# A change to a kernel

A Trainium2 kernel in raw Bass. Each change is traced through the code before it is run; then its result is given, and at the end why.

## The inputs

From the reference program:

~~~python
kernel_name = 'mk_adaln_d1_jaxref_r8_2bd802'
~~~

The reference program's inputs, by name, type and shape:

~~~text
L0_attn_x: float32 [8, 512, 128]
L0_attn_Wqkv: float32 [384, 128]
L0_attn_bqkv: float32 [384]
L0_attn_Wout: float32 [128, 128]
L0_attn_bout: float32 [128]
L0_attn_gamma: float32 [128]
L0_attn_beta: float32 [128]
L0_ffn_ln1_w: float32 [128]
L0_ffn_ln1_b: float32 [128]
L0_ffn_w_qkv: float32 [128, 384]
L0_ffn_w_proj: float32 [128, 128]
L0_ffn_ln2_w: float32 [128]
L0_ffn_ln2_b: float32 [128]
L0_ffn_gate_w: float32 [128, 8]
L0_ffn_gate_b: float32 [8]
L0_ffn_w1: float32 [8, 128, 512]
L0_ffn_w2: float32 [8, 512, 128]
L0_c: float32 [8, 128]
L0_wmod: float32 [128, 768]
~~~

## The kernel

This version passes the check below. Parts that the changes do not touch are left out, as marked.

~~~python
import concourse.bass as bass
from concourse import mybir
from contextlib import ExitStack
F32 = mybir.dt.float32
BF16 = mybir.dt.bfloat16
I32 = mybir.dt.int32
U32 = mybir.dt.uint32
ALU = mybir.AluOpType
ACT = mybir.ActivationFunctionType
AX = mybir.AxisListType.X
P = 128
B = 8
# ... lines 13 to 15 left out
E = D // H
C = L // P
T = B * C
# ... lines 19 to 22 left out
G = 4
GH = H // G
VW = 32
S = H // 2
KR = 6 * E
# ... lines 28 to 32 left out
LIN_HALF = [(p // GH) % 2 for p in range(H)]
LIN_SLOT = [GH * (p // (2 * GH)) + p % GH for p in range(H)]
# ... lines 35 to 43 left out
def adaln_kernel(nc, x, wqkv, bqkv, wout, bout, gamma, beta, ln1_w, ln1_b, w_qkv, w_proj,
# ... lines 45 to 52 left out
    with top:
        def sb(name, shape, dt=F32, ctx=top):
            return ctx.enter_context(nc.sbuf_tensor(name, shape, dt))
        k.bank = [top.enter_context(nc.psum_tensor(f"bank{i}", [P, 4 * P], F32)) for i in range(4)]
        k.pair = [top.enter_context(nc.psum_tensor(f"pair{i}", [P, 8 * P], F32)) for i in range(2)]
# ... lines 58 to 62 left out
        k.qs = [sb(f"q_stack{i}", [P, S, L], BF16) for i in range(2)]
        k.ks = [sb(f"k_stack{i}", [P, 2, S, L], BF16) for i in range(2)]
# ... lines 65 to 101 left out
def setup_phase(nc, k):
    with ExitStack() as ctx:
        def sb(name, shape, dt=F32):
            return ctx.enter_context(nc.sbuf_tensor(name, shape, dt))
        def sem(name):
            return ctx.enter_context(nc.semaphore(name))
# ... lines 108 to 121 left out
        mraw = sb("mraw", [P, B, 4 * D])
        sgn = sb("sgn", [P, 2, B * D])
        mag = sb("mag", [P, 2, B * D])
        zero = sb("zero", [P, D])
        s_w = sem("weights_in")
        s_x = sem("x_in")
        s_v = sem("vector_step")
        s_e = sem("silu_exp")
        s_t = sem("transposed")
        s_m = sem("modulation_ready")
        s_me = sem("modulation_copied")
        s_z = sem("zero_ready")
        s_zd = sem("zeros_written")
        def row(ap, n):
            return ap.rearrange("(o d) -> o d", o=1).to_broadcast([P, n])
        loads = [
            (k.cst[:], k.consts),
            (c_raw[:], k.c_in),
            (wm[:], k.wmod),
            (wo_raw[:], k.wout),
            (ws_raw[:], k.w_qkv),
            (k.gatew[:], k.gate_w),
            (gamma_r[:], row(k.gamma, D)),
            (beta_r[:], row(k.beta, D)),
            (bv_raw[:], row(k.bqkv[2 * D:3 * D], D)),
            (k.BO, row(k.bout, D)),
            (k.L2W, row(k.ln2_w, D)),
            (k.L2B, row(k.ln2_b, D)),
            (k.gateb[:], row(k.gate_b, NE)),
            (k.lnw[:, 0:1], k.ln1_w.rearrange("(d o) -> d o", o=1)),
            (k.lnw[:, 1:2], k.ln1_b.rearrange("(d o) -> d o", o=1)),
        ]
        for z in range(2):
            for half in range(2):
                rows_of = k.wqkv[z * D:(z + 1) * D, :].rearrange("(s h e) d -> h e s d", h=2, e=E)
                bias_of = k.bqkv[z * D:(z + 1) * D].rearrange("(s h e o) -> h e s o", h=2, e=E, o=1)
                loads.append((wl_raw[64 * half:64 * half + 64, z, :], rows_of[half]))
                loads.append((k.bq2[64 * half:64 * half + 64, z:z + 1], bias_of[half]))
        for p in range(0, H, GH):
            vrows = k.wqkv[2 * D:3 * D, :].rearrange("(j h e) d -> h j e d", h=2, e=E)
            loads.append((wl_raw[E * p:E * (p + GH), 2, :], vrows[LIN_HALF[p], LIN_SLOT[p]:LIN_SLOT[p] + GH]))
            for half in range(2):
                prow = k.w_proj.rearrange("(j h e) d -> h j e d", h=2, e=E)
                q = p + 2 * half
                loads.append((k.wproj[E * q:E * (q + 2), :], prow[half, SOFT_SLOT[q]:SOFT_SLOT[q] + 2]))
        NL = len(loads)
        with nc.Block() as block:
            @block.sync
            def _(sp):
                with nc.allow_non_contiguous_dma("columns of biases"):
                    for dst, src in loads:
                        sp.dma_start(dst, src).then_inc(s_w, 16)
                xv = k.x.rearrange("b (c p) d -> p (b c) d", p=P)
                for i in range(4):
                    sp.dma_start(k.tiles(k.x_all[:], T)[:, i * C * 2:(i + 1) * C * 2, :],
                                 xv[:, i * C * 2:(i + 1) * C * 2, :]).then_inc(s_x, 16)
                sp.wait_ge(s_z, 1)
                sp.dma_start(k.xs_dram.rearrange("(j p) d -> p j d", p=P), k.rep(zero[:], MT)).then_inc(s_zd, 16)
                sp.wait_ge(s_x, 64)
                sp.wait_ge(s_zd, 16)
            @block.gpsimd
            def _(pool):
                pool.memset(zero[:], 0.0).then_inc(s_z, 1)
# ... lines 185 to 190 stand in the diff
                act.activation(c_exp[:], c_raw[:], ACT.Exp, scale=-1.0).then_inc(s_e, 1)
                for b in range(B):
                    act.wait_ge(s_m, b + 2)
                    act.activation(mraw[:, b, :], k.bank[b % 2][:], ACT.Copy).then_inc(s_me, 1)
            @block.tensor
            def _(pe):
# ... lines 197 to 206 stand in the diff
                last.then_inc(s_m, 1)
                for b in range(B):
                    if b >= 2:
                        pe.wait_ge(s_me, b - 1)
                    pe.matmul(k.bank[b % 2][:], ctb[:, b, :], wm[:, 2 * D:NM * D],
                              start=True, stop=True).then_inc(s_m, 1)
            @block.vector
            def _(dve):
                step = [0]
                def done(ins):
                    step[0] += 1
                    ins.then_inc(s_v, 1)
                def after(n=None):
                    dve.wait_ge(s_v, step[0] if n is None else n)
# ... lines 221 to 229 stand in the diff
                done(dve.reciprocal(c_rec[:], c_exp[:]))
                after()
                done(dve.tensor_tensor(c_silu[:], c_raw[:], c_rec[:], ALU.mult))
                dve.wait_ge(s_w, 16 * NL)
                for half in range(2):
                    for dst, src in ((wo_pos[:], wo_raw[:]), (k.BV, bv_raw[:])):
                        done(dve.tensor_copy(
                            dst.rearrange("p (a h f) -> p a h f", a=2, h=2)[:, :, half, :].rearrange("p a (j e) -> p a j e", e=E),
                            src.rearrange("p (a j h e) -> p a j h e", a=2, h=2, e=E)[:, :, :, half, :]))
                dve.wait_ge(s_t, 5)
                done(dve.tensor_copy(k.wlt[:], k.bank[0][:, 0:3 * P]))
                done(dve.tensor_copy(k.woutt[:], k.bank[0][:, 3 * P:4 * P]))
                done(dve.tensor_copy(k.identb[:], k.ident))
                dve.wait_ge(s_w, 16 * NL)
                done(dve.tensor_scalar(k.bq2[:, 2:4], k.bq2[:, 0:2], FEAT_EPS, None, ALU.add))
                done(dve.tensor_copy(ct[:], k.bank[1][:, 0:B]))
                after()
                done(dve.tensor_copy(ctb[:, 0:4, :], ct[:, 0:4].unsqueeze(2).to_broadcast([P, 4, P])))
                done(dve.tensor_copy(ctb[:, 4:8, :], ct[:, 4:8].unsqueeze(2).to_broadcast([P, 4, P])))
                for z in range(2):
                    for half in range(2):
                        done(dve.tensor_copy(
                            k.wsm[:, z * D + 64 * half:z * D + 64 * half + 64].rearrange("p (e s) -> p s e", e=E),
                            ws_raw[:, z * D:(z + 1) * D].rearrange("p (s h e) -> p s h e", h=2, e=E)[:, :, half, :]))
                for half in range(2):
                    done(dve.tensor_copy(
                        k.wsm[:, 2 * D:3 * D].rearrange("p (g h j e) -> p g h j e", g=G, h=2, e=E)[:, :, half],
                        ws_raw[:, 2 * D:3 * D].rearrange("p (g j h e) -> p g j h e", g=G, h=2, e=E)[:, :, :, half, :]))
                dve.wait_ge(s_m, 1)
                done(dve.tensor_copy(k.sat[:], k.bank[2][:, 0:B]))
                done(dve.tensor_scalar(k.ca1t[:], k.bank[2][:, B:2 * B], 1.0, None, ALU.add))
                dve.wait_ge(s_me, B)
                for i, j in enumerate((0, 3)):
                    g = mraw[:, :, j * D:(j + 1) * D]
                    sg = sgn[:, i, :].rearrange("p (b d) -> p b d", b=B)
                    mg = mag[:, i, :].rearrange("p (b d) -> p b d", b=B)
                    done(dve.tensor_scalar(sg, g, 0.0, 2.0, ALU.is_ge, ALU.mult))
                    after()
                    done(dve.tensor_scalar(sg, sg, -1.0, None, ALU.add))
                    after()
                    done(dve.tensor_tensor(mg, g, sg, ALU.mult))
                    after()
                    done(dve.tensor_scalar(mg, mg, 0.25, None, ALU.max))
                    after()
                    if i == 0:
                        done(dve.tensor_tensor(mg, mg, sg, ALU.mult))
                        after()
                        done(dve.tensor_tensor(k.tiles(k.mod4[:, 0:B * D], B), mg, k.rep(gamma_r[:], B), ALU.mult))
                        done(dve.tensor_tensor(k.tiles(k.mod4[:, B * D:2 * B * D], B), mg, k.rep(beta_r[:], B), ALU.mult))
                    else:
                        done(dve.tensor_tensor(k.tiles(k.gb_all[:], B), mg, sg, ALU.mult))
                done(dve.tensor_scalar(k.tiles(k.mod4[:, 2 * B * D:3 * B * D], B), mraw[:, :, 2 * D:3 * D], 1.0, None, ALU.add))
                done(dve.tensor_copy(k.tiles(k.mod4[:, 3 * B * D:4 * B * D], B), mraw[:, :, D:2 * D]))
                after()
U4 = 4
def part(parts, u, z, i):
    return parts[:, (6 * u + 3 * z + i) * L:(6 * u + 3 * z + i + 1) * L]
def store_parts(sp, k, parts, it, u, s_p3, s_ps):
    sp.wait_ge(s_p3, it * 2 * U4 + 2 * u + 4)
    sp.dma_start(k.parts_dram[bass.ds(it * U4 + u, 1)].rearrange("b z p l -> p (b z) l"),
                 k.tiles(parts[:, u * 6 * L:(u + 1) * 6 * L], 6)).then_inc(s_ps[u], 16)
STACK_LOADS = [(side, half, i) for i in range(3) for side in range(2) for half in range(2)]
N_STACK = len(STACK_LOADS) * 16
def load_stack(sp, k, u, b, side, half, i):
    rows, first = 3 - i, (0, 3, 5)[i]
    r = 64 * half + E * first
    dst = (k.ks[u][r:r + E * rows, half] if side else k.qs[u][r:r + E * rows]).rearrange("p s l -> p (s l)")
    src = k.parts_dram[bass.ds(b, 1)].rearrange("b (z i) (h e s) l -> z i h (b e) (s l)", z=2, h=2, e=E)[side]
    src = src[0:rows, half] if side else src[i:i + 1, half].to_broadcast([rows, E, S * L])
    sp.dma_start(dst, src).then_inc(k.s_stk[u], 16)
def norm_stats(dve, k, st, mv, ve, src, n, s_st, s_mv, s_ve, base_st, base_mv):
# ... lines 301 to 308 left out
    dve.tensor_scalar(ve[:], mv[:, :, 1], LN_EPS, None, ALU.add).then_inc(s_ve, 1)
def linear_prepare(nc, k):
    N = U4 * C
    with ExitStack() as ctx:
        def sb(name, shape, dt=F32):
            return ctx.enter_context(nc.sbuf_tensor(name, shape, dt))
        def sem(name):
            return ctx.enter_context(nc.semaphore(name))
# ... lines 317 to 331 left out
        s_v, s_vc, s_kt, s_kc = sem("a_v"), sem("a_v_copied"), sem("a_k_transposed"), sem("a_k_copied")
        s_ps = [sem(f"a_parts_stored{u}") for u in range(U4)]
        with nc.Block() as block:
# ... lines 335 to 348 left out
            def _(dve):
                with dve.Fori(0, B // U4) as it:
# ... lines 351 to 359 left out
                    def features(u):
                        for z in range(2):
# ... lines 362 to 364 left out
                            dve.tensor_scalar(rl[:, z, :], k.bank[4 + 2 * (u % 2) + z][:], k.bq2[:, 2 + z:3 + z],
                                              FEAT_EPS, ALU.add, ALU.max).then_inc(s_rl, 1)
                        for z in range(2):
# ... lines 368 to 375 left out
                            dve.scalar_tensor_tensor(f, ex[:, z, :], 1.0, rl[:, z, :],
                                                     ALU.min, ALU.add).then_inc(s_ph, 1)
# ... lines 378 to 388 left out
                    for u in range(U4):
                        dve.wait_ge(s_v, it * U4 + u + 1)
                        dve.tensor_tensor(k.tiles(k.v_all[:, bass.ds(it * (N * D) + u * C * D, C * D)], C),
                                          k.tiles(k.bank[u][:], C), k.rep(k.BV, C), ALU.add).then_inc(s_vc, 1)
# ... lines 393 to 408 left out
            def _(act):
                with act.Fori(0, B // U4) as it:
# ... lines 411 to 415 left out
                    def features(u):
# ... lines 417 to 420 left out
                        for z in range(2):
# ... lines 422 to 426 left out
                            act.activation(part(parts, u, z, 0),
                                           f, ACT.Copy).then_inc(s_p1, 1)
                        for z in range(2):
                            n = 2 * u + z
                            act.wait_ge(s_r1, it * 2 * U4 + n + 1)
                            act.activation(part(parts, u, z, 1),
                                           r1[:, z, :], ACT.Copy).then_inc(s_p2, 1)
                    for u in range(U4):
                        features(u)
                    for u in range(U4):
                        act.wait_ge(s_kt, it * U4 + u + 2)
                        act.activation(k.h_all[:, bass.ds(it * (N * D) + u * C * D, C * D)], k.bank[u][:],
                                       ACT.Copy).then_inc(s_kc, 1)
            @block.tensor
            def _(pe):
                pe.sem_inc(s_tr, 1)
                pe.sem_inc(s_kt, 1)
                with pe.Fori(0, B // U4) as it:
# ... lines 445 to 459 left out
                    for u in range(U4):
# ... lines 461 to 465 left out
                        last.then_inc(s_v, 1)
# ... lines 467 to 475 left out
def linear_attend(nc, k):
    with ExitStack() as ctx:
        def sb(name, shape, dt=F32):
            return ctx.enter_context(nc.sbuf_tensor(name, shape, dt))
        def sem(name):
            return ctx.enter_context(nc.semaphore(name))
        qs, ks = k.qs, k.ks
        kt = [sb(f"b_kt{i}", [P, C * D]) for i in range(2)]
# ... lines 484 to 486 left out
        nt = sb("b_nt", [P, 2, G * P])
        den = sb("b_den", [P, 2, H])
        on = sb("b_on", [P, 2, D])
# ... lines 490 to 499 left out
        NU = C * G
        EPS = FEAT_EPS * E ** 0.5
        with nc.Block() as block:
# ... lines 503 to 525 left out
            def _(pe):
                pe.sem_inc(s_fin, 2)
                with pe.Fori(0, B // 2) as it:
                    for u in range(2):
# ... lines 530 to 541 left out
                        def products(n):
                            c, g = n // G, n % G
                            pe.wait_ge(s_am, b * NU + n + 1)
                            for j in range(GH):
                                half, slot = LIN_HALF[GH * g + j], LIN_SLOT[GH * g + j]
                                last = pe.matmul(b_at[n % 2][:, j * P:(j + 1) * P],
                                                 ks[u][:, half, slot, c * P:(c + 1) * P],
                                                 qs[u][:, slot, c * P:(c + 1) * P],
                                                 start=True, stop=True)
                            last.then_inc(s_at, 1)
                        def numerators(n):
                            c, g = n // G, n % G
# ... lines 554 to 569 left out
                        def turn(c):
                            pe.wait_ge(s_nt, b * C + c + 3)
                            pe.wait_ge(s_on, b * C + c + 1)
                            for g in range(G):
                                last = pe.transpose(b_tr[:, g * P:(g + 1) * P], nt[:, c % 2, g * P:(g + 1) * P], k.ident)
# ... lines 575 to 586 left out
                        for n in range(NU):
# ... lines 588 to 590 left out
                            c, g = n // G, n % G
# ... lines 592 to 604 left out
            def _(dve):
# ... lines 606 to 610 left out
                with dve.Fori(0, B) as b:
# ... lines 612 to 623 left out
                    def normalise(c):
                        dve.wait_ge(s_tr, b * C + c + 1)
                        heads = b_tr[:].rearrange("p (h w) -> p h w", h=H)
                        dve.tensor_scalar(den[:, c % 2, :], heads[:, :, E], EPS, None, ALU.add).then_inc(s_de, 1)
# ... lines 628 to 635 left out
                    for n in range(NU):
                        masked(n)
                        if n >= G and n % G == 2:
                            normalise(n // G - 1)
                    normalise(C - 1)
                    dve.wait_ge(s_y, b * C + C)
                    dve.tensor_tensor(k.tiles(k.v_all[:, bass.ds(b * (C * D), C * D)], C), k.tiles(b_y[:], C),
                                      k.rep(k.BO, C), ALU.add).then_inc(s_yc, 1)
            @block.scalar
            def _(act):
                act.sem_inc(s_nt, 2)
                act.sem_inc(s_oc, 1)
                with act.Fori(0, B) as b:
                    def numerators_out(c):
                        act.wait_ge(s_nm, b * NU + (c + 1) * G)
                        act.wait_ge(s_tr, b * C + c - 1) if c >= 2 else None
                        act.activation(nt[:, c % 2, :], b_nm[c % 2][:], ACT.Copy).then_inc(s_nt, 1)
                    def output_out(c):
                        act.wait_ge(s_oT, b * C + c + 1)
                        act.activation(ot[:, c % 2, :], b_ot[:, 0:P], ACT.Copy).then_inc(s_oc, 1)
                    for c in range(C):
                        numerators_out(c)
# ... lines 658 to 660 left out
def softmax_prepare(nc, k):
    N = U4 * C
    with ExitStack() as ctx:
        def sb(name, shape, dt=F32):
            return ctx.enter_context(nc.sbuf_tensor(name, shape, dt))
        def sem(name):
            return ctx.enter_context(nc.semaphore(name))
# ... lines 668 to 677 left out
        s_z, s_t1, s_ln, s_xn = sem("c_x_shifted"), sem("c_scaled"), sem("c_layernorms"), sem("c_normed")
        s_tr, s_ht, s_pj = sem("c_transposed"), sem("c_h_ready"), sem("c_projected")
        s_p1, s_r1, s_p2, s_p3 = sem("c_part1"), sem("c_rest1"), sem("c_part2"), sem("c_part3")
        s_v, s_vc = sem("c_v"), sem("c_v_copied")
        s_ps = [sem(f"c_parts_stored{u}") for u in range(U4)]
        with nc.Block() as block:
# ... lines 684 to 699 left out
            def _(dve):
                with dve.Fori(0, B // U4) as it:
                    for m, (src, dst, gain) in enumerate(((k.v_all, k.x_all, k.G_OF), (k.x_all, k.h_all, k.CB_OF))):
# ... lines 703 to 710 left out
                        if m == 0:
                            dve.wait_ge(s_z, it * U4 + U4)
                        for i in range(N):
                            shift = (tile_at(k.x_all, it, i) if m == 0 else
                                     k.mod4[:, bass.ds(it * (U4 * D) + k.SB_OF + (i // C) * D, D)])
                            dve.scalar_tensor_tensor(tile_at(dst, it, i), tmp[:, i * D:(i + 1) * D], rs[:, m, i:i + 1],
                                                     shift, ALU.mult, ALU.add).then_inc(s_ln, 1)
# ... lines 718 to 733 left out
            def _(pool):
                pool.sem_inc(s_p3, 2)
                with pool.Fori(0, B // U4) as it:
                    for u in range(U4):
                        xu = k.tiles(k.x_all[:, bass.ds(it * (N * D) + u * C * D, C * D)], C)
                        pool.tensor_tensor(xu, xu, k.mod4[:, bass.ds(it * (U4 * D) + k.B_OF + u * D, D)]
                                           .unsqueeze(1).to_broadcast([P, C, D]), ALU.add).then_inc(s_z, 1)
# ... lines 741 to 751 left out
            def _(act):
                act.sem_inc(s_vc, 1)
                with act.Fori(0, B // U4) as it:
# ... lines 755 to 757 left out
                                       bias=k.lnw[:, 1:2], scale=k.lnw[:, 0:1]).then_inc(s_ht, 1)
                    for u in range(U4):
                        for z in range(2):
                            act.wait_ge(s_pj, it * 2 * U4 + 2 * u + z + 1)
                            if z == 0:
                                act.wait_ge(s_ps[u], it * 16 + 16)
                            act.activation(part(parts, u, z, 0),
                                           k.bank[4 + 2 * (u % 2) + z][:], ACT.Copy).then_inc(s_p1, 1)
                        for z in range(2):
                            act.wait_ge(s_r1, it * 2 * U4 + 2 * u + z + 1)
                            act.activation(part(parts, u, z, 1),
                                           r1[:, z, :], ACT.Copy).then_inc(s_p2, 1)
                        act.wait_ge(s_v, it * U4 + u + 1)
                        act.activation(k.v_all[:, bass.ds(it * (N * D) + u * C * D, C * D)], k.bank[u][:],
                                       ACT.Copy).then_inc(s_vc, 1)
            @block.tensor
            def _(pe):
                with pe.Fori(0, B // U4) as it:
                    for u in range(U4):
                        if u == 0:
                            pe.wait_ge(s_vc, it * U4 + 1)
                        pe.wait_ge(s_xn, it * N + (u + 1) * C)
                        for c in range(C):
                            i = u * C + c
                            last = pe.transpose(k.bank[u][:, c * P:(c + 1) * P], xn[:, i * D:(i + 1) * D], k.ident)
                        last.then_inc(s_tr, 1)
                    for u in range(U4):
                        pe.wait_ge(s_ht, it * U4 + u + 1)
                        if u >= 2:
                            pe.wait_ge(s_r1, it * 2 * U4 + 2 * (u - 1))
                        for z in range(2):
                            pe.matmul(k.bank[4 + 2 * (u % 2) + z][:], k.wsm[:, z * D:(z + 1) * D],
                                      ht[:, u * L:(u + 1) * L], start=True, stop=True).then_inc(s_pj, 1)
                        for c in range(C):
                            last = pe.matmul(k.bank[u][:, c * P:(c + 1) * P], ht[:, u * L + c * P:u * L + (c + 1) * P],
                                             k.wsm[:, 2 * D:3 * D], start=True, stop=True)
                        last.then_inc(s_v, 1)
def wait(eng, sem, value):
    if isinstance(value, int) and value <= 0:
        return
    eng.wait_ge(sem, value)
def paired(eng, body):
    body(0, True, False)
    with eng.Fori(1, B // 2 - 1) as it:
        body(it, False, False)
    body(B // 2 - 1, False, True)
def softmax_attend(nc, k):
    with ExitStack() as ctx:
        def sb(name, shape, dt=F32):
            return ctx.enter_context(nc.sbuf_tensor(name, shape, dt))
        def sem(name):
            return ctx.enter_context(nc.semaphore(name))
        qs, ks = k.qs, k.ks
        vp = [sb(f"d_vp{i}", [P, C, H, VW]) for i in range(2)]
        mx = sb("d_mx", [P, 2, 4 * C])
        mneg = sb("d_mneg", [P, 2, 4 * C], BF16)
        mt = sb("d_mt", [4 * C, 2, P], BF16)
        den = sb("d_den", [P, 2, H])
        on = sb("d_on", [P, 2, D])
        ot = sb("d_ot", [P, 2, D])
        nt = k.fq_all[:].rearrange("p (u g q) -> p u g q", u=2, g=G)
        pt = k.mod4[:].rearrange("p (r x f) -> p r x f", r=2, x=2)
        s_init, s_vp = sem("d_init"), sem("d_values")
# ... lines 821 to 826 stand in the diff
        b_m, b_num, b_misc, b_s = [k.bank[0], k.bank[1]], k.bank[2], k.bank[3], k.pair
        NG = 2 * G
        SCALE = E ** -0.5
        with nc.Block() as block:
            @block.sync
            def _(sp):
                def rows(i, n):
                    wait(sp, s_mc, n + 1)
                    u, g = (i // G) % 2, i % G
                    for half in range(2):
                        r = 64 * half + KR
                        sp.dma_start(qs[u][r:r + 1, 2 * g:2 * g + 2, :], mt[8 * half:8 * half + 8, i % 2, :]).then_inc(s_row[i % 2], 16)
                def body(it, first, last):
                    for i in range(NG):
                        n = it * NG + i
                        u, g = i // G, i % G
# ... lines 843 to 848 stand in the diff
                            rows(i + 1, n + 1)
                rows(0, 0)
                paired(sp, body)
            @block.gpsimd
            def _(pool):
                for u in range(2):
                    pool.memset(vp[u][:], 0.0).then_inc(s_init, 1)
                wait(pool, s_init, 2)
                for u in range(2):
                    pool.memset(vp[u][:, :, :, E:E + 1], 1.0).then_inc(s_init, 1)
                def body(it, first, last):
                    for u in range(2):
                        b = it * 2 + u
                        wait(pool, s_pv, (b - 1) * (G * C))
                        for c in range(C):
                            pool.tensor_copy(vp[u][:, c, :, 0:E],
                                             k.v_all[:, bass.ds(b * (C * D) + c * D, D)].rearrange("p (h e) -> p h e", h=H)
                                             ).then_inc(s_vp, 1)
                paired(pool, body)
            @block.tensor
            def _(pe):
                def max_scores(i, n, x):
# ... lines 871 to 880 stand in the diff
                    wait(pe, s_fh, n - 1 - G)
                    pe.transpose(b_misc[0:4 * C, 0:P // 2].bitcast(BF16), mneg[:, i % 2, :], k.identb[:]).then_inc(s_mt, 1)
                def scores(i, n, kt, x):
                    u, g = i // G, i % G
                    if kt == 0 and x == 0:
                        wait(pe, s_row[i % 2], (n - i % 2) * 16 + 32)
                    wait(pe, s_e, n * 8 + 2 * kt + x - 1)
                    for half in range(2):
                        slot = 2 * g + x
                        last = pe.matmul(b_s[x][:, half * L:(half + 1) * L], ks[u][:, half, slot, kt * P:(kt + 1) * P],
# ... lines 891 to 897 stand in the diff
                        if g == 0:
                            wait(pe, s_vp, n * 1 + C)
                    for q in range(GH):
                        last = pe.matmul(b_num[VW * q:VW * (q + 1), :], vp[u][:, kt, GH * g + q, :],
                                         pt[:, kt % 2, q % 2, (q // 2) * L:(q // 2 + 1) * L],
                                         start=(kt == 0), stop=(kt == C - 1), tile_position=(0, VW * q),
                                         skip_group_check=True)
                    last.then_inc(s_pv, 1)
                def finish(i, n, step, turns):
                    u, c = (i // G + 1) % 2, i % G
                    f = n - G
                    if step == 0:
                        wait(pe, s_ne, n - c)
                        wait(pe, s_fh, f)
                        if turns:
                            wait(pe, s_mc, n + 2)
                        for g in range(G):
                            last = pe.transpose(b_misc[:, g * P:(g + 1) * P], nt[:, u, g, c * P:(c + 1) * P], k.ident)
                        last.then_inc(s_ft, 1)
                    elif step == 1:
                        wait(pe, s_fo, f + 1)
                        pe.transpose(b_misc[:, 0:P], on[:, c % 2, :], k.ident).then_inc(s_fb, 1)
                    else:
                        wait(pe, s_fe, f + 1)
                        pe.matmul(b_misc[:, 0:P], ot[:, c % 2, :], k.wproj[:], start=True, stop=True).then_inc(s_fp, 1)
                def body(it, first, last):
                    for i in range(NG):
                        n = it * NG + i
# ... lines 926 to 954 stand in the diff
            @block.vector
            def _(dve):
                def maximum(i, n, x):
                    qt, jj, half = x // 4, x // 2 % 2, x % 2
                    col = half * 8 + jj * 4 + qt
                    wait(dve, s_m, n * 16 + x + 1)
                    dve.reduce_max(mx[:, i % 2, col:col + 1], b_m[x % 2][:], AX).then_inc(s_mr, 1)
                def negate(i, n):
                    wait(dve, s_mr, n * 16 + 16)
                    wait(dve, s_mt, n - 1)
                    dve.tensor_scalar(mneg[:, i % 2, :], mx[:, i % 2, :], -1.0, None, ALU.mult).then_inc(s_mn, 1)
                def maxima_out(i, n):
                    wait(dve, s_mt, n + 1)
                    wait(dve, s_row[i % 2], (n - i % 2) * 16)
                    dve.tensor_copy(mt[:, i % 2, :], b_misc[0:4 * C, 0:P // 2].bitcast(BF16)).then_inc(s_mc, 1)
                def normalise(i, n):
                    c, f = i % G, n - G
                    heads = b_misc[:].rearrange("p (h w) -> p h w", h=H)
                    wait(dve, s_ft, f + 1)
                    dve.tensor_copy(den[:, c % 2, :], heads[:, :, E]).then_inc(s_fd, 1)
                    wait(dve, s_fd, f + 1)
                    dve.reciprocal(den[:, c % 2, :], den[:, c % 2, :]).then_inc(s_fr, 1)
                    wait(dve, s_fr, f + 1)
                    dve.tensor_tensor(on[:, c % 2, :].rearrange("p (h e) -> p h e", h=H), heads[:, :, 0:E],
                                      den[:, c % 2, :].unsqueeze(2).to_broadcast([P, H, E]), ALU.mult).then_inc(s_fo, 1)
                def add(i, n):
                    f = n - G
                    wait(dve, s_fp, f + 1)
                    y = k.h_all[:, bass.ds(f * D, D)]
                    dve.tensor_tensor(y, y, b_misc[:, 0:P], ALU.add).then_inc(s_fh, 1)
                def body(it, first, last):
                    for i in range(NG):
                        n = it * NG + i
                        ahead = not (last and i + 2 >= NG)
                        behind = not (first and i < G)
                        for kt in range(C):
# ... lines 991 to 1002 stand in the diff
                        if ahead:
                            negate(i + 2, n + 2)
                for n in range(2):
                    for x in range(16):
                        maximum(n, n, x)
# ... lines 1008 to 1013 stand in the diff
            @block.scalar
            def _(act):
                def probs(i, n, kt, x):
                    wait(act, s_s, n * 8 + 2 * kt + x + 1)
                    if x == 0:
                        wait(act, s_pv, n * C + kt - 1)
                    act.activation(pt[:, kt % 2, x, :], b_s[x][:], ACT.Exp, scale=SCALE).then_inc(s_e, 1)
                def output_out(i, n):
                    wait(act, s_fb, n - G + 1)
# ... lines 1023 to 1029 stand in the diff
                        for kt in range(C):
                            probs(i, n, kt, 0)
# ... lines 1032 to 1039 stand in the diff
    with ExitStack() as ctx:
        def sb(name, shape, dt=F32):
            return ctx.enter_context(nc.sbuf_tensor(name, shape, dt))
        k.logits = sb("e_logits", [P, T * NE])
        k.slot_u = sb("e_slot_u", [P, T], U32)
        k.expert_i = sb("e_expert_i", [P, MT], I32)
        k.w1_all = sb("e_w1", [P, NE * HID])
        k.w2_all = sb("e_w2", [P, NE * HID])
        gate(nc, k)
        sort_tokens(nc, k)
        run_experts(nc, k)
        add_experts(nc, k)
def gate(nc, k):
    N = U4 * C
    with ExitStack() as ctx:
        def sb(name, shape, dt=F32):
            return ctx.enter_context(nc.sbuf_tensor(name, shape, dt))
        def sem(name):
            return ctx.enter_context(nc.semaphore(name))
        st = sb("e_st", [P, N, 6])
        mv = sb("e_mv", [P, N, 2])
        ve = sb("e_ve", [P, N])
        rs = sb("e_rs", [P, N])
        xn = sb("e_xn", [P, N * D])
        tmp = sb("e_tmp", [P, N * D])
        ht = sb("e_ht", [P, U4 * L])
        s_w = sem("e_weights_in")
        s_st, s_mv, s_ve, s_rs = sem("e_stats"), sem("e_means"), sem("e_variances"), sem("e_rstd")
        s_t1, s_xn, s_cp = sem("e_scaled"), sem("e_normed"), sem("e_normed_copied")
        s_tr, s_ht, s_gl, s_lg = sem("e_transposed"), sem("e_transposed_out"), sem("e_gate_products"), sem("e_logits_out")
        with nc.Block() as block:
            @block.sync
            def _(sp):
                for e in range(NE):
                    sp.dma_start(k.w1_all[:, e * HID:(e + 1) * HID], k.w1[e]).then_inc(s_w, 16)
                    sp.dma_start(k.w2_all[:, e * HID:(e + 1) * HID].rearrange("p (c d) -> p c d", c=HC),
                                 k.w2[e].rearrange("(c p) d -> p c d", p=P)).then_inc(s_w, 16)
                sp.wait_ge(s_w, 16 * 2 * NE)
            @block.vector
            def _(dve):
                with dve.Fori(0, B // U4) as it:
                    norm_stats(dve, k, st, mv, ve, lambda i: k.h_all[:, bass.ds(it * (N * D) + i * D, D)], N,
                               s_st, s_mv, s_ve, it * N, it * N)
                    for i in range(N):
                        dve.scalar_tensor_tensor(tmp[:, i * D:(i + 1) * D], k.h_all[:, bass.ds(it * (N * D) + i * D, D)],
                                                 mv[:, i, 0:1], k.L2W, ALU.subtract, ALU.mult).then_inc(s_t1, 1)
                    dve.wait_ge(s_rs, it + 1)
                    dve.wait_ge(s_t1, it * N + N)
                    for i in range(N):
                        dve.scalar_tensor_tensor(xn[:, i * D:(i + 1) * D], tmp[:, i * D:(i + 1) * D],
                                                 rs[:, i:i + 1], k.L2B, ALU.mult, ALU.add).then_inc(s_xn, 1)
                    for u in range(U4):
                        dve.wait_ge(s_gl, it * U4 + u + 1)
                        dve.tensor_tensor(k.tiles(k.logits[:, bass.ds((it * N + u * C) * NE, C * NE)], C),
                                          k.tiles(k.bank[4 + u][:, 0:C * NE], C), k.rep(k.gateb[:], C),
                                          ALU.add).then_inc(s_lg, 1)
                    dve.wait_ge(s_cp, it * U4 + U4)
            @block.gpsimd
            def _(pool):
                with pool.Fori(0, B // U4) as it:
                    pool.wait_ge(s_ve, it + 1)
                    pool.tensor_tensor(rs[:], ve[:], k.halfneg[:], ALU.pow).then_inc(s_rs, 1)
            @block.scalar
            def _(act):
                with act.Fori(0, B // U4) as it:
                    for u in range(U4):
                        act.wait_ge(s_tr, it * U4 + u + 1)
                        act.activation(ht[:, u * L:(u + 1) * L], k.bank[u][:], ACT.Copy).then_inc(s_ht, 1)
                        act.activation(k.fq_all[:, bass.ds(it * (N * D) + u * C * D, C * D)],
                                       xn[:, u * C * D:(u + 1) * C * D], ACT.Copy).then_inc(s_cp, 1)
# ... lines 1110 to 1125 left out
def sort_tokens(nc, k):
    with ExitStack() as ctx:
        def sb(name, shape, dt=F32):
            return ctx.enter_context(nc.sbuf_tensor(name, shape, dt))
        def sem(name):
            return ctx.enter_context(nc.semaphore(name))
# ... lines 1132 to 1141 left out
        slot = sb("f_slot", [P, T])
        past = sb("f_past", [P, MT, NE])
        expert = sb("f_expert", [P, MT])
        s_oh, s_pr, s_v, s_slot, s_out = (sem("f_onehot_ready"), sem("f_products"), sem("f_vector_step"),
# ... lines 1146 to 1153 left out
        with nc.Block() as block:
            @block.vector
            def _(dve):
                step = [0]
                def done(ins):
                    step[0] += 1
                    ins.then_inc(s_v, 1)
                def after():
                    dve.wait_ge(s_v, step[0])
                def running_sums(src, bufs, n, width):
                    d, i = 1, 0
                    while d < n:
                        dst, w = bufs[i % 2], d * width
                        done(dve.tensor_tensor(dst[:, w:], src[:, w:], src[:, :(n - d) * width], ALU.add))
# ... lines 1168 to 1196 left out
                done(dve.tensor_tensor(flat(row[:]), flat(row[:]), sums, ALU.add))
                after()
                done(dve.tensor_tensor(row[:], row[:], k.rep(base[:], T), ALU.add))
# ... lines 1200 to 1202 left out
                done(dve.reduce_sum(slot[:], row[:], AX))
                after()
                dve.tensor_copy(k.slot_u[:], slot[:]).then_inc(s_slot, 1)
# ... lines 1206 to 1227 left out
def run_experts(nc, k):
    with ExitStack() as ctx:
        def sb(name, shape, dt=F32):
            return ctx.enter_context(nc.sbuf_tensor(name, shape, dt))
        def sem(name):
            return ctx.enter_context(nc.semaphore(name))
# ... lines 1234 to 1257 left out
        with nc.Block() as block:
            @block.sync
            def _(sp):
                def load(it, j, u, first, last):
# ... lines 1262 to 1265 left out
            def _(pe):
# ... lines 1267 to 1285 left out
                def body(it, j, u, first, last):
# ... lines 1287 to 1289 left out
                    if not (first and u == 0):
# ... lines 1291 to 1295 left out
            def _(dve):
# ... lines 1297 to 1300 left out
                def body(it, j, u, first, last):
# ... lines 1302 to 1306 left out
                    if not (first and u < 2):
# ... lines 1308 to 1312 left out
            def _(act):
# ... lines 1314 to 1316 left out
                def body(it, j, u, first, last):
                    wait(act, s_up, j + 1)
                    act.activation(hid[u][:], b_up[u][:], ACT.Gelu_apprx_tanh).then_inc(s_g, 1)
                    if not (first and u < 2):
# ... lines 1321 to 1328 left out
def add_experts(nc, k):
    with ExitStack() as ctx:
        def sem(name):
            return ctx.enter_context(nc.semaphore(name))
        s_g = [sem(f"h_gathered{b}") for b in range(B)]
        s_y, s_m, s_o, s_out = sem("h_summed"), sem("h_gated"), sem("h_ready"), sem("h_stored")
        with nc.Block() as block:
# ... lines 1336 to 1342 left out
            def _(dve):
                for b in range(B):
# ... lines 1345 to 1347 left out
                    dve.tensor_tensor(m, m, k.tiles(k.h_all[:, cols], C), ALU.add).then_inc(s_y, 1)
# ... lines 1349 to 1351 left out
                    dve.tensor_tensor(m, m, k.tiles(k.x_all[:, cols], C), ALU.add).then_inc(s_o, 1)
# ... lines 1353 to 1393 left out
~~~

## The check

Each version is built for the chip and then run in the instruction-level simulator with its race detector on. The run must end, and the outputs must be finite and agree with the reference within bounds. A version can fail by a data race, a semaphore race, a deadlock, NaN or inf, wrong values, a read of memory that it has not written, or a refusal by the build. The simulator fills memory that was never written with NaN and refuses most reads of bytes that still belong to an earlier tile.

## Change 1, to the kernel above

~~~diff
--- before.py
+++ after.py
@@ -185,6 +185,9 @@
                 pool.memset(k.halfneg[:], -0.5)
                 for u in range(2):
                     pool.memset(k.qs[u][:], 0.0)
+                pool.wait_ge(s_v, 2)
+                pool.memset(k.ks[1][32:64, 0], 1.0)
+                pool.memset(k.ks[1][96:128, 1], 1.0)
             @block.scalar
             def _(act):
                 act.wait_ge(s_w, 16 * NL)
@@ -197,10 +200,10 @@
                 pe.wait_ge(s_w, 16 * NL)
                 for z in range(3):
                     pe.transpose(k.bank[0][:, z * P:(z + 1) * P], wl_raw[:, z, :], k.ident).then_inc(s_t, 1)
-                pe.wait_ge(s_v, 13)
+                pe.wait_ge(s_v, 11)
                 pe.transpose(k.bank[0][:, 3 * P:4 * P], wo_pos[:], k.ident).then_inc(s_t, 1)
                 pe.transpose(k.bank[1][:, 0:B], c_silu[:], k.ident[0:B, 0:B]).then_inc(s_t, 1)
-                pe.wait_ge(s_v, 20)
+                pe.wait_ge(s_v, 18)
                 for j in range(2):
                     last = pe.matmul(k.bank[2][:, j * B:(j + 1) * B], wm[:, j * D:(j + 1) * D], ct[:],
                                      start=True, stop=True)
@@ -221,9 +224,8 @@
                 for u in range(2):
                     done(dve.memset(k.ks[u][:], 0.0))
                 after()
-                for u in range(2):
-                    for half in range(2):
-                        done(dve.memset(k.ks[u][64 * half + 32:64 * half + 64, half], 1.0))
+                done(dve.memset(k.ks[0][32:64, 0], 1.0))
+                done(dve.memset(k.ks[0][96:128, 1], 1.0))
                 dve.wait_ge(s_e, 1)
                 done(dve.tensor_scalar(c_exp[:], c_exp[:], 1.0, None, ALU.add))
                 after()
@@ -821,6 +823,7 @@
         s_m, s_mr, s_mn, s_mt, s_mc = (sem("d_max_scores"), sem("d_maxima"), sem("d_negated"),
                                        sem("d_maxima_turned"), sem("d_maxima_copied"))
         s_row = [sem(f"d_maxima_rows{i}") for i in range(2)]
+        s_zero = [sem(f"d_rows_cleared{i}") for i in range(2)]
         s_s, s_e, s_pv, s_ne = sem("d_scores"), sem("d_probs"), sem("d_values_summed"), sem("d_numerators_out")
         s_ft, s_fd, s_fr, s_fo = sem("d_turned"), sem("d_denominators"), sem("d_reciprocals"), sem("d_normalised")
         s_fb, s_fe, s_fp, s_fh = sem("d_turned_back"), sem("d_output_copied"), sem("d_projected"), sem("d_y_ready")
@@ -843,6 +846,9 @@
                         if g < 2 and not (last and u == 1):
                             if g == 0:
                                 wait(sp, s_pv, n * C)
+                                for half in range(2):
+                                    r = 64 * half + KR
+                                    sp.dma_start(qs[1 - u][r:r + 1, :, :], qs[1 - u][r + 1:r + 2, :, :]).then_inc(s_zero[1 - u], 16)
                             for load in STACK_LOADS[6 * g:6 * g + 6]:
                                 load_stack(sp, k, 1 - u, it * 2 + u + 1, *load)
                         if not (last and i == NG - 1):
@@ -871,10 +877,11 @@
                     u, g = (i // G) % 2, i % G
                     if g == 0 and x == 0:
                         wait(pe, k.s_stk[u], (n - i) * (N_STACK // NG) + (i // NG + 1 + B // 2) * N_STACK)
+                        wait(pe, s_zero[u], (n - i) * (32 // NG) + (i // NG + u) * 32)
                     qt, jj, half = x // 4, x // 2 % 2, x % 2
-                    r, slot = 64 * half, 2 * g + jj
+                    slot = 2 * g + jj
                     wait(pe, s_mr, n * 16 + x - 1)
-                    pe.matmul(b_m[x % 2][:], qs[u][r:r + KR, slot, qt * P:(qt + 1) * P], ks[u][r:r + KR, half, slot, :],
+                    pe.matmul(b_m[x % 2][:], qs[u][:, slot, qt * P:(qt + 1) * P], ks[u][:, half, slot, :],
                               start=True, stop=True).then_inc(s_m, 1)
                 def turn_maxima(i, n):
                     wait(pe, s_mn, n + 1)
@@ -891,7 +898,7 @@
                                          qs[u][:, slot, :], start=True, stop=True)
                     last.then_inc(s_s, 1)
                 def values(i, n, kt):
-                    u, g = i // G, i % G
+                    u, g = (i // G) % 2, i % G
                     wait(pe, s_e, n * 8 + 2 * kt + 2)
                     if kt == 0:
                         wait(pe, s_ne, n)
@@ -926,29 +933,28 @@
                         ahead = not (last and i + 2 >= NG)
                         behind = not (first and i < G)
                         for kt in range(C):
-                            scores(i, n, kt, 0)
+                            for x in range(2):
+                                if ahead:
+                                    max_scores(i + 2, n + 2, 4 * kt + x)
+                                scores(i, n, kt, x)
                             if ahead:
-                                max_scores(i + 2, n + 2, 4 * kt)
-                            scores(i, n, kt, 1)
-                            if ahead:
-                                max_scores(i + 2, n + 2, 4 * kt + 1)
+                                max_scores(i + 2, n + 2, 4 * kt + 2)
+                                max_scores(i + 2, n + 2, 4 * kt + 3)
                             if kt == 0 and not (last and i + 1 >= NG):
                                 turn_maxima(i + 1, n + 1)
                             if kt and behind:
                                 finish(i, n, kt - 1, not (last and i == NG - 1))
-                            if ahead:
-                                max_scores(i + 2, n + 2, 4 * kt + 2)
                             if kt:
                                 values(i, n, kt - 1)
-                            if ahead:
-                                max_scores(i + 2, n + 2, 4 * kt + 3)
-                        values(i, n, C - 1)
+                            elif not (first and i == 0):
+                                values(i - 1, n - 1, C - 1)
                 wait(pe, s_init, 4)
                 for n in range(2):
                     for x in range(16):
                         max_scores(n, n, x)
                 turn_maxima(0, 0)
                 paired(pe, body)
+                values(NG - 1, B * G - 1, C - 1)
                 for c in range(C):
                     for step in range(3):
                         finish(c, B * G + c, step, False)
@@ -991,12 +997,12 @@
                             if ahead:
                                 maximum(i + 2, n + 2, 4 * kt)
                                 maximum(i + 2, n + 2, 4 * kt + 1)
-                            if kt == 0 and not (last and i + 1 >= NG):
+                            if kt == 0 and not (first and i <= G):
+                                add(i - 1, n - 1)
+                            if kt == 1 and not (last and i + 1 >= NG):
                                 maxima_out(i + 1, n + 1)
-                            if kt == 1 and behind:
+                            if kt == 2 and behind:
                                 normalise(i, n)
-                            if kt == 3 and behind:
-                                add(i, n)
                             if ahead:
                                 maximum(i + 2, n + 2, 4 * kt + 2)
                                 maximum(i + 2, n + 2, 4 * kt + 3)
@@ -1008,6 +1014,7 @@
                     negate(n, n)
                 maxima_out(0, 0)
                 paired(dve, body)
+                add(NG - 1, B * G - 1)
                 for c in range(C):
                     normalise(c, B * G + c)
                     add(c, B * G + c)
@@ -1023,7 +1030,7 @@
                     act.activation(ot[:, i % 2, :], b_misc[:, 0:P], ACT.Copy).then_inc(s_fe, 1)
                 def numerators_out(i, n):
                     wait(act, s_pv, n * C + C)
-                    act.activation(nt[:, i // G, i % G, :], b_num[:], ACT.Copy).then_inc(s_ne, 1)
+                    act.activation(nt[:, (i // G) % 2, i % G, :], b_num[:], ACT.Copy).then_inc(s_ne, 1)
                 def body(it, first, last):
                     for i in range(NG):
                         n = it * NG + i
@@ -1032,8 +1039,10 @@
                             if kt == 3 and not (first and i < G):
                                 output_out(i, n)
                             probs(i, n, kt, 1)
-                        numerators_out(i, n)
+                            if kt == 0 and not (first and i == 0):
+                                numerators_out(i - 1, n - 1)
                 paired(act, body)
+                numerators_out(NG - 1, B * G - 1)
                 for c in range(C):
                     output_out(c, B * G + c)
 def route_phase(nc, k):
~~~

### Trace

1. Hunks in order.
- H1: Pool waits `s_v >= 2`, then writes 1.0 into `ks[1][32:64, 0]` and `ks[1][96:128, 1]`, with no increment.
- H2: PE waits on `s_v` go 13→11 and 20→18.
- H3: DVE keeps only the two `ks[0]` ones-memsets.
- H4: new semaphores `s_zero[0..1]`.
- H5: SP, at `g == 0`, copies row `r+1` of `qs[1-u]` into row `r = 64*half + KR`, +16 each on `s_zero[1-u]`.
- H6: `max_scores` waits on `s_zero[u]` and contracts over all 128 partitions of `qs`, `ks`.
- H7: `values` takes `u` modulo 2.
- H8: PE body reordered; `values(C-1)` moves to kt=0 of the next n, plus a tail call.
- H9, H10: DVE `add` moves to kt=0 of the next n, `maxima_out` to kt=1, `normalise` to kt=2, plus a tail `add`.
- H11, H12: ACT `numerators_out` moves to kt=0 of the next n, plus a tail call.

2. Constants. The kt loop makes 16 maxima as `4*kt+0..3`, so C=4, L=512, NG=8. `mt[8*half:8*half+8]` and `S = H//2` with slots `2g+jj` give S=8, H=16, E=8, KR=48. n runs 0..31.

3. Setup counts (H1 to H3). Old DVE steps: zero memsets 1-2, ones 3-6, add 7, reciprocal 8, mult 9, four copies 10-13. New: ones 3-4, copies 8-11, so 11 matches. The `ct` copy was step 14,15,16,17,18 after them: `wlt` 14, `woutt` 15, `identb` 16, `bq2` 17, `ct` 18, two `ctb` 19-20. New end is 18, which matches. Pool's `s_v >= 2` follows both zero memsets, so the ones land on zeroed `ks[1]`. Start partitions 32 and 96 are those DVE used. The readers sit in later blocks; the block exit is not printed.

4. `s_zero` values. SP clears at i=0 (buffer 1) and i=4 (buffer 0, skipped in the last trip). PE waits `(n-i)*4 + (i//8 + u)*32`. Prologue: u=0 gives 0, and row 48 of `qs[0]` is zero from setup unless left-out lines write it. it=0, i=2: argument 4, u=1, wait 32, met by the clear at n=0. it=0, i=6: argument 8, wait 32 on `s_zero[0]`, met at n=4. it=1, i=2: wait 64. Last trip: 128 on `s_zero[1]`, four clears. Each wait is a full pair, and the next pair needs `s_pv` that follows that PE wait. No ambiguity.

5. The clear DMA. Source rows 49 and 113 are zeroed in setup; stack loads cover rows 0..47 of each half (`first=5, rows=1` ends at 48) and `rows` writes row 48 only. Does the clear overwrite row 48 under a reader? `wait(sp, s_pv, n*C)` means `values(n-1, 3)` is complete, which PE issues after all scores of n-1; the Trainium skill's page "PSUM — Partial Sum Buffer" states matmuls complete in program order. Against the earlier `rows` DMAs into row 48: scores waited on `s_row` first. Against the next `rows` write: it waits `s_mc`, downstream of `max_scores`, which waited on `s_zero`. Closed.

6. The wider `max_scores` read against `rows`. `max_scores(i+2)` reads row 48 at slot `2g+jj` of group n+2; `rows(n+1)` writes slots of group n+1, disjoint columns, 1024 bytes per slot. `rows(n+2)` follows `negate(n+2)`, which waits `s_mr >= (n+2)*16+16`. So the maxima see zero in row 48 and the value is unchanged. For other-half rows, `ks[u][:, half]` is zero there, as `scores` needs.

7. Progress around SP at n=4. The clear and loads for `qs[0]` need `s_pv >= 16`, from `values(3,3)` at PE n=4 kt=0. That needs `s_e >= 32`, and `turn_maxima(5)` before it needs `s_mn >= 6` and `s_fh >= 0`. The loads are consumed at n=6 (argument 8). The position of `rows(5)` after six loads only delays PE n=5. No cycle.

8. `b_misc` users in the new order, for a middle n with f = n-4.
- `turn_maxima(n+1)` at kt=0 writes columns 0:64 and waits `s_fh >= (n+1)-1-4 = n-4`. `add` for m raises `s_fh` to m-3, so n-4 is `add(n-1)`. DVE runs it at kt=0 after maxima x=0,1. PE's x=2,3 wait `s_mr` for those two only. `add(n-1)` waits `s_fp >= n-4`, from finish step 2 at n-1 kt=3. Ordered, no cycle.
- First use: n=5, guard `i <= G` false, `add(4,4)` with f=0, `s_fh` becomes 1; `turn_maxima(6)` waits 1.
- finish step 0 at kt=1 waits `s_mc >= n+2`, from `maxima_out(n+1)` at DVE kt=1 after x=4,5. PE issued x=6,7 before, needing only x=4,5 reduced. `maxima_out` waits `s_row[i % 2] >= (n - i % 2) * 16` in its own arguments, an earlier `rows` pair. Met.
- finish step 1 at kt=2 waits `s_fo`; DVE runs `normalise` after x=8,9 and before x=10,11. PE's x=10,11 wait `s_mr >= base+9, base+10`, satisfied. Met.
- finish step 2 at kt=3 waits `s_fe` from `output_out`, placed after `probs(3,0)`; both scores of kt=3 are issued already.

9. `nt` and `b_num`. finish step 0 waits `s_ne >= n-c`; at n=4 that is `numerators_out(3)`, at ACT n=4 kt=0 after `s_pv >= 16`, issued by PE at kt=0. Met. `values(n,0)` at kt=1 waits `s_ne >= n`, so `start=True` follows the copy. `values(n-1,3)` waits `s_e >= 8(n-1)+8`. ACT's `probs(n,0,0)` waits `s_pv >= 4n-1`, which is `values(n-1,2)` reading `pt[:,0]`; `probs(n,1,0)` waits `4n`, `values(n-1,3)` reading `pt[:,1]`. With i=0, `i-1=-1` gives u=1, g=3, correct for n-1. Overwrite of `nt[:, u, 0]`: `numerators_out(8)` at ACT n=9 against finish(7) transposes reading u=0. It waits `s_pv >= 36`, matmuls issued after those transposes.

10. `vp` refill. Pool waits `s_pv >= (b-1)*16`, all values of batch b-2 including the delayed one at n=4(b-1), kt=0. `vp` for b is needed at n=4b. No cycle.

11. `b_m` and `b_s`. x waits `s_mr >= base+x-1`, the reduce of x-2 in the same bank. `scores` waits `s_e` for the previous use of `b_s[x]`. Both unchanged.

12. Last trip and tail. At n=31 `turns` is false and no maxima remain; finish step 0 waits `s_fh >= 27`, from `add(30)` at kt=0. Tail: `values(31,3)`, then finish(32) waits `s_ne >= 32` and `s_fh >= 28`, from the tail `numerators_out` and `add(7,31)`, which waits `s_fp >= 28`. Totals match.

13. Same-engine neighbours. `add(n-1)` reads `b_misc` and writes `h_all`, next to reduces on `mx`; no shared bytes. `numerators_out` sits between `probs` calls with other outputs. `mneg` slot reuse keeps `s_mt >= n-1`. Pool's zero memset of `qs[1]` precedes memsets of a different tensor.

14. Weighing. No printed line shows an unordered access, a wrong count or a cycle. The riskiest new access is the clear of row 48 of `qs[1-u]`, closed before by `wait(sp, s_pv, n * C)` and after by `wait(pe, s_zero[u], ...)`. A lesser risk is the unsignalled Pool memset into `ks[1]`, which rests on the block exit. The forecast is a pass.

Verdict before the run: it passes the check (chance of passing: 77 in 100).

### Result

The version failed with a data race.

~~~text
RaceCondition: Serialization hazard (Pool instruction with Q7 core 2 writing SBUF partitions 32-47 then Pool instruction with Q7 core 0 writing SBUF partitions 32-47): the earlier instruction is Pool instruction #8 and engine Pool is only synchronized with Pool instructions through #4 when the current instruction issues; two Q7 cores both reading, or both writing, the same 16 SBUF partitions at the same time can corrupt data and hang the Pool engine (seen on trn2 hardware). Make the Pool engine wait for the earlier instruction's completion before it issues the current one.
Earlier instruction:
I-100 :  PL Memset out=[dt.bfloat16@q_stack1_set:[[4096, 128], [1, 4096]]] mode=Const constant=0 
Current instruction:
I-102 :  PL Memset wait:S[vector_step]>=2 out=[dt.bfloat16@k_stack1_set+262144:[[8192, 32], [1, 4096]]] mode=Const constant=16256 
~~~

## Trying a fix

The message names two Pool memsets of `setup_phase`: #8, `q_stack1` (`k.qs[1][:]`, all partitions), and the ones-memset into `k_stack1` over 32 partitions (`k.ks[1][32:64, 0]`), which change 1 added. Q7 cores are counted from an operand's start partition, 16 partitions each. In #8, core 2 therefore writes 32-47; in the new memset, core 0 does. `pool.wait_ge(s_v, 2)` orders Pool behind the Vector memsets only, so Pool is synchronized with itself just through #4. Core 0 may start while core 2 still works on #8. `k.ks[1][96:128, 1]` has the same slip: core 0 on 96-111 against core 6. The repair must make Pool wait for its full-width memsets before the first shifted one. The two shifted memsets touch different partitions and need nothing between them. A separate semaphore leaves SP's wait on `s_z` and the `s_v` counts alone.

~~~diff
--- before.py
+++ after.py
@@ -133,4 +133,5 @@
         s_z = sem("zero_ready")
         s_zd = sem("zeros_written")
+        s_q = sem("queries_zeroed")
         def row(ap, n):
             return ap.rearrange("(o d) -> o d", o=1).to_broadcast([P, n])
@@ -185,5 +186,6 @@
                 pool.memset(k.halfneg[:], -0.5)
                 for u in range(2):
-                    pool.memset(k.qs[u][:], 0.0)
+                    pool.memset(k.qs[u][:], 0.0).then_inc(s_q, 1)
+                pool.wait_ge(s_q, 2)
                 pool.wait_ge(s_v, 2)
                 pool.memset(k.ks[1][32:64, 0], 1.0)
~~~

Both `qs` memsets complete before Pool passes `s_q >= 2`, and each core finishes its earlier memsets first, so both ones-memsets start with all cores idle. Nothing else uses `s_q`, and neither memset waits on anything, so no cycle arises. One more semaphore is held only in setup. The remaining risk is a fault hidden behind this early stop: Pool work after the block exit, or the reordered softmax loop, where the recount of `s_zero`, `s_fh` and `s_ne` found none. Chance of passing: 83 in 100.

The patched version passed the check.

The run confirms that the wait on `s_q` closes the fault and that the reordered softmax loop passes the check; the patched version was not run on a chip. The patch cures the fault and gives up only the overlap of the ones-memsets with the `qs` memsets. The forecast's "both ones-memsets start with all cores idle" is false: nothing makes the second wait for the first, which is harmless, as their partitions differ.

## Why change 1 failed

Where two Pool instructions put different Q7 cores on the same 16 partitions and both write or both read there, the earlier one's completion has to be waited for even if the tensors share no byte, because the cores meet on partitions, not on addresses. That rule comes from the message. The Trainium skill's page "GPSIMD Engine Reference" states that consecutive Pool instructions are no barrier between cores.

Before the change, the `qs` memsets ended Pool's setup stream with no partition-offset instruction behind them. The message reports corruption and hangs on trn2.

The trace in hindsight. Step 13 reached the pair and dismissed it: "Pool's zero memset of `qs[1]` precedes memsets of a different tensor." It assumed that disjoint bytes make two Pool instructions independent. Step 3 added "Start partitions 32 and 96 are those DVE used", carrying what held on DVE over to an engine of eight separately running cores, and it tested `s_v >= 2` only against DVE's zero memsets.

Step 14's "No printed line shows an unordered access" is therefore false. Its lesser risk was the order between the unsignalled memsets into `ks[1]` and their later readers. These memsets are still unsignalled in the patched version, and the check found no race there; the block exit on which that order rests is not printed. The `s_v` counts (11, 18) and the `s_zero` counts (32, 64, 128) recount correctly.

To carry over. When an instruction is moved to or added on Pool, count the cores from the start partition of each operand, and do the same for the Pool instructions before and after it. Where different cores would both write, or both read, the same 16 partitions, the later instruction must wait for the completion of the earlier one, even in another tensor; where the same core serves them, this hazard does not arise. A read of what a different core wrote needs the wait too. A wait on another engine's semaphore does not give that order unless the increments it counts are themselves ordered after the completion of those Pool instructions.
